# A change to a kernel

A Trainium2 kernel in raw Bass. Each change is traced through the code before it is run; then its result is given, and at the end why.

## The inputs

From the reference program:

~~~python
kernel_name = 'mk_decoder_preln_d1_seqx_r2_804d99'
~~~

The reference program's inputs, by name, type and shape:

~~~text
x: float32 [4, 1024, 512]
ctx_1024: float32 [4, 2048, 512]
L0_attn_q_heads: float32 [512, 512]
L0_attn_k_heads: float32 [512, 512]
L0_attn_v_heads: float32 [512, 512]
L0_attn_output_proj: float32 [512, 512]
L0_xattn_W_q: float32 [512, 512]
L0_xattn_W_k: float32 [512, 512]
L0_xattn_W_v: float32 [512, 512]
L0_xattn_W_o: float32 [512, 512]
L0_xattn_b_o: float32 [512]
L0_ffn_gate_W: float32 [512, 4]
L0_ffn_gate_b: float32 [4]
L0_ffn_W1: float32 [4, 512, 512]
L0_ffn_b1: float32 [4, 512]
L0_ffn_g1: float32 [4, 512]
L0_ffn_be1: float32 [4, 512]
L0_ffn_W2: float32 [4, 512, 512]
L0_ffn_b2: float32 [4, 512]
L0_ffn_g2: float32 [4, 512]
L0_ffn_be2: float32 [4, 512]
~~~

## The kernel

This version passes the check below. Parts that the changes do not touch are left out, as marked.

~~~python
import numpy as np
import concourse.bass as bass
import concourse.mybir as mybir
from contextlib import ExitStack
F32, F32R, BF16 = mybir.dt.float32, mybir.dt.float32r, mybir.dt.bfloat16
ACT = mybir.ActivationFunctionType
ALU = mybir.AluOpType
AX = mybir.AxisListType
P = 128
BATCH, SEQ, CTX = 4, 1024, 2048
D, HEADS, DK = 512, 16, 32
KT = D // P
HG = HEADS // 4
EXPERTS = 4
CH = 512
TPC = CH // P
EPS = 1e-5
MASKED = -2.0 ** 127
class Signal:
    def __init__(self, nc, ctx, name, per, credit=0, step=1):
        self.sem = nc.alloc_semaphore(name)
        self.per, self.credit, self.step = per, credit, step
    def give_credit(self, eng):
        eng.sem_inc(self.sem, self.credit * self.step)
    def at(self, it, n):
        return it * (self.per * self.step) + (n + self.credit) * self.step
def build_constants(nc, ident, ident_b, mask, neg_half):
    with ExitStack() as ctx:
        made = nc.alloc_semaphore("constants_made")
        block = ctx.enter_context(nc.Block())
        @block.gpsimd
        def _(pool):
            pool.memset(ident[:, :], 0.0).then_inc(made, 1)
            pool.memset(mask[:, :], 0.0).then_inc(made, 1)
            pool.memset(neg_half[:, :], -0.5).then_inc(made, 1)
            pool.memset(ident_b[:, :], 0.0).then_inc(made, 1)
            pool.wait_ge(made, 4)
            pool.affine_select(out=ident_b[:, :], in_=ident_b[:, :], compare_op=ALU.not_equal, fill=1.0,
                               base=0, pattern=[[-1, P]], channel_multiplier=1).then_inc(made, 1)
            pool.affine_select(out=ident[:, :], in_=ident[:, :], compare_op=ALU.not_equal, fill=1.0,
                               base=0, pattern=[[-1, P]], channel_multiplier=1).then_inc(made, 1)
            pool.affine_select(out=mask[:, :], in_=mask[:, :], compare_op=ALU.is_ge, fill=MASKED,
                               base=0, pattern=[[-1, P]], channel_multiplier=1).then_inc(made, 1)
            pool.wait_ge(made, 7)
def load_weights(nc, name, weights, hi, lo, ident):
    with ExitStack() as ctx:
        raw = ctx.enter_context(nc.sbuf_tensor(f"{name}_raw", [P, 2, KT, D], F32))
        turned = ctx.enter_context(nc.psum_tensor(f"{name}_turned", [P, KT, D], F32))
        loaded = [nc.alloc_semaphore(f"{name}_loaded{u}") for u in range(2)]
        turned_ready = nc.alloc_semaphore(f"{name}_turned")
        hi_ready = nc.alloc_semaphore(f"{name}_hi")
        lo_ready = nc.alloc_semaphore(f"{name}_lo")
        block = ctx.enter_context(nc.Block())
        @block.sync
        def _(sp):
            for n, (w, _) in enumerate(weights):
                if n >= 2:
                    sp.wait_ge(lo_ready, n - 1)
                sp.dma_start(raw[:, n % 2], w.rearrange("(k p) n -> p k n", p=P)).then_inc(loaded[n % 2], 16)
        @block.tensor
        def _(pe):
            done = 0
            for n, (_, transposed) in enumerate(weights):
                if not transposed:
                    continue
                pe.wait_ge(loaded[n % 2], 16 * (n // 2 + 1))
                if n:
                    pe.wait_ge(lo_ready, n)
                for k in range(KT):
                    for m in range(KT):
                        mm = nc.tensor.transpose(turned[:, k, m * P:(m + 1) * P],
                                                 raw[:, n % 2, m, k * P:(k + 1) * P], ident[:, :])
                done += 1
                mm.then_inc(turned_ready, 1)
# ... lines 75 to 81 left out
        def _(act):
            seen = 0
            for n in range(len(weights)):
                src, seen = source(act, n, seen)
                nc.scalar.activation(hi[:, n], src, ACT.Copy).then_inc(hi_ready, 1)
        @block.vector
        def _(dve):
            seen = 0
            for n in range(len(weights)):
                src, seen = source(dve, n, seen)
                dve.wait_ge(hi_ready, n + 1)
                nc.vector.tensor_tensor(lo[:, n], src, hi[:, n].bitcast(F32),
                                        ALU.subtract).then_inc(lo_ready, 1)
# ... lines 95 to 97 left out
        sb = lambda n, shape, dt=F32: ctx.enter_context(nc.sbuf_tensor(f"{name}_{n}", shape, dt))
        sig = lambda n, per, credit=0, step=1: Signal(nc, ctx, f"{name}_{n}", per, credit, step)
        w_hi = sb("w_hi", [P, len(weights), KT, D], F32R)
        w_lo = sb("w_lo", [P, len(weights), KT, D], F32R)
# ... lines 102 to 104 left out
        stats = sb("stats", [P, TPC, 6])
        mean_var = sb("mean_var", [P, TPC, 2])
        var_eps = sb("var_eps", [P, TPC])
        rstd = sb("rstd", [P, TPC])
# ... lines 109 to 113 left out
        turned = [ctx.enter_context(nc.psum_tensor(f"{name}_turned{n}", [P, KT, P], F32)) for n in range(2)]
        acc = [ctx.enter_context(nc.psum_tensor(f"{name}_acc{n}", [P, D], F32)) for n in range(4)]
        loaded = [sig(f"loaded{u}", chunks // 2, step=16) for u in range(2)]
        step = sig("dve_step", 3 * chunks)
        rooted = sig("rooted", chunks)
        waited = sig("waited", 1)
        normed = sig("normed", chunks, 2)
        turned_ready = sig("turned_ready", TPC * chunks, 8)
        hi_ready = sig("xt_hi_ready", TPC * chunks)
        lo_ready = sig("xt_lo_ready", TPC * chunks, 2)
# ... lines 124 to 129 left out
        stored = [sig(f"stored{s}", stores[s] * chunks, 4, step=16) for s in range(4)]
        block = ctx.enter_context(nc.Block())
# ... lines 132 to 171 left out
        def _(pool):
            if not norm:
                return
            def root(it, u):
                pool.wait_ge(step.sem, step.at(it, 3 * u + 3))
                pool.wait_ge(normed.sem, normed.at(it, u))
                nc.gpsimd.tensor_tensor(rstd[:, :], var_eps[:, :], neg_half[:, :], ALU.pow).then_inc(rooted.sem, 1)
            root(0, 0)
            root(0, 1)
            passes(pool, lambda it, u, more: root(it, u + 2) if more or u + 2 < chunks else None)
# ... lines 182 to 198 left out
            def normalise(it, u):
                dve.wait_ge(rooted.sem, rooted.at(it, u + 1))
                dve.wait_ge(turned_ready.sem, turned_ready.at(it, TPC * (u - 1)))
                for t in range(TPC):
                    last = nc.vector.tensor_scalar(x_n[:, u % 2, t, :], x_in[:, u % 2, t, :],
                                                   mean_var[:, t, 0:1], rstd[:, t:t + 1],
                                                   ALU.subtract, ALU.mult)
                last.then_inc(normed.sem, 1)
# ... lines 207 to 268 left out
            def turn(it, u, t):
                if t == 0 and norm:
                    pe.wait_ge(normed.sem, normed.at(it, u + 1))
                elif t == 0:
                    pe.wait_ge(loaded[u % 2].sem, loaded[u % 2].at(it, u // 2 + 1))
                pe.wait_ge(lo_ready.sem, lo_ready.at(it, TPC * u + t - 1))
                for k in range(KT):
                    mm = nc.tensor.transpose(turned[t % 2][:, k, :], x_n[:, u % 2, t, k * P:(k + 1) * P], ident[:, :])
                mm.then_inc(turned_ready.sem, 1)
# ... lines 278 to 301 left out
def attend(nc, name, q_parts, k_parts, v, out_t, keys, causal, ident, ident_b, mask):
    HALVES = keys // 1024
    QC = SEQ // 256
    steps = [(w, qc, half) for w in range(2) for qc in range(QC) for half in range(HALVES)]
    G = len(steps)
    NCH = 2 * QC
    SETS = keys // P
    PASSES = BATCH * HG // 2
    GROW, WEIGH, SPREAD, SPREAD_COPY = (1, 3, 4, 5) if HALVES == 2 else (0, 1, 2, 3)
    with ExitStack() as ctx:
        sb = lambda n, shape, dt=F32: ctx.enter_context(nc.sbuf_tensor(f"{name}_{n}", shape, dt))
        sig = lambda n, per, credit=0, step=1: Signal(nc, ctx, f"{name}_{n}", per, credit, step)
# ... lines 314 to 325 left out
        part = sb("part", [P, 2, HALVES, 256])
        mixed = sb("mixed", [P, 2, 256]) if HALVES == 2 else part[:, :, 0, :]
        scores = [ctx.enter_context(nc.psum_tensor(f"{name}_scores{n}", [P, 1024], F32)) for n in range(2)]
        turned = [ctx.enter_context(nc.psum_tensor(f"{name}_turned{n}", [P, 2, 256], F32)) for n in range(2)]
        out_ps = [ctx.enter_context(nc.psum_tensor(f"{name}_out{n}", [P, 2, 256], F32)) for n in range(2)]
# ... lines 331 to 340 left out
        loaded = [sig(f"loaded{w}", 8 + SETS // 8, step=16) for w in range(2)]
# ... lines 342 to 349 left out
        waited = sig("waited", 1)
# ... lines 351 to 356 left out
        stored = [sig(f"stored{c}", NCH // 2, 1, step=16) for c in range(2)]
        block = ctx.enter_context(nc.Block())
# ... lines 359 to 445 left out
            def turn(it, s, k):
                n = tiles_before(s) + k
                if k == 0:
                    pe.wait_ge(exped.sem, exped.at(it, 8 * (s + 1)))
                for a in range(2):
                    pe.wait_ge(copied[a].sem, copied[a].at(it, n))
                    for h in (2 * a, 2 * a + 1):
                        for t in range(first_query(s, k) // P, 2):
                            mm = nc.tensor.transpose(turned[a][:, h % 2, t * P:(t + 1) * P],
                                                     probs[:, s % 2, 4 * t + h, k * P:(k + 1) * P], ident[:, :])
                    mm.then_inc(turned_r[a].sem, 1)
# ... lines 457 to 594 left out
def project_out(nc, name, attn_t, weight, bias, residual, out, ident):
    with ExitStack() as ctx:
        sb = lambda n, shape, dt=F32: ctx.enter_context(nc.sbuf_tensor(f"{name}_{n}", shape, dt))
        sig = lambda n, per, credit=0, step=1: Signal(nc, ctx, f"{name}_{n}", per, credit, step)
        w_hi = sb("w_hi", [P, 1, KT, D], F32R)
        w_lo = sb("w_lo", [P, 1, KT, D], F32R)
# ... lines 601 to 605 left out
        row = sb("row", [P, D])
        y = sb("y", [P, 2, TPC, D])
        acc = [ctx.enter_context(nc.psum_tensor(f"{name}_acc{n}", [P, D], F32)) for n in range(4)]
        loaded = [sig(f"loaded{u}", 2, step=16) for u in range(2)]
        row_loaded = sig("row_loaded", 0)
        biased = sig("biased", 2)
        waited = sig("waited", 1)
        hi_ready = sig("a_hi_ready", 2)
        lo_ready = sig("a_lo_ready", 2, 2)
        acc_ready = sig("acc_ready", 8, 16)
        added = sig("added", 8, 16)
        stored = [sig(f"stored{u}", 1, 1, step=16) for u in range(2)]
        block = ctx.enter_context(nc.Block())
# ... lines 619 to 625 left out
        out_v = out.rearrange("(c t p) d -> c p t d", p=P, t=TPC)
# ... lines 627 to 650 left out
        def _(act):
            def split_hi(it, u):
                act.wait_ge(loaded[u % 2].sem, loaded[u % 2].at(it, 2 * (u // 2 + 1)))
                act.wait_ge(acc_ready.sem, acc_ready.at(it, 4 * (u - 1)))
                nc.scalar.activation(a_hi[:, u % 2], a_in[:, u % 2], ACT.Copy).then_inc(hi_ready.sem, 1)
            split_hi(0, 0)
            passes(act, lambda it, u, more: split_hi(it, u + 1) if more or u == 0 else None)
# ... lines 658 to 683 left out
        def _(pe):
            acc_ready.give_credit(pe)
            with pe.Fori(0, BATCH) as it:
                for u in range(2):
                    pe.wait_ge(lo_ready.sem, lo_ready.at(it, u + 1))
                    for t in range(TPC):
                        pe.wait_ge(added.sem, added.at(it, 4 * (u - 1) + t + 1))
                        i = 0
                        for a, w in ((a_hi, w_hi), (a_hi, w_lo), (a_lo, w_hi)):
                            for k in range(KT):
                                mm = nc.tensor.matmul(acc[t][:, :], a[:, u, k, t * P:(t + 1) * P], w[:, 0, k, :],
                                                      start=i == 0, stop=i == 11)
                                i += 1
                        mm.then_inc(acc_ready.sem, 1)
def route(nc, name, src, gate_w, gate_b, y_hi, y_lo, base, gates, ident, neg_half):
    with ExitStack() as ctx:
        sb = lambda n, shape, dt=F32: ctx.enter_context(nc.sbuf_tensor(f"{name}_{n}", shape, dt))
        sig = lambda n, per, credit=0, step=1: Signal(nc, ctx, f"{name}_{n}", per, credit, step)
# ... lines 702 to 708 left out
        stats = sb("stats", [P, TPC, 6])
        mean_var = sb("mean_var", [P, TPC, 2])
        var_eps = sb("var_eps", [P, TPC])
        rstd = sb("rstd", [P, TPC])
# ... lines 713 to 721 left out
        turned = [ctx.enter_context(nc.psum_tensor(f"{name}_turned{n}", [P, KT, P], F32)) for n in range(2)]
        g_ps = ctx.enter_context(nc.psum_tensor(f"{name}_g_ps", [P, CH], F32))
# ... lines 724 to 728 left out
        loaded = [sig(f"loaded{u}", 1, step=16) for u in range(2)]
        step = sig("dve_step", 2 * 12)
        rooted = sig("rooted", 2)
        waited = sig("waited", 1)
        normed = sig("normed", 2, 1)
        based = sig("based", 2, 2)
        turned_ready = sig("turned_ready", 2 * TPC, 8)
        hi_ready = sig("hi_ready", 2 * TPC)
        lo_ready = sig("lo_ready", 2 * TPC, 2)
        scored = sig("scored", 2, 2)
        rows = sig("rows", 2, 1)
# ... lines 740 to 743 left out
        stored = [sig(f"stored{u}", 2, 2, step=16) for u in range(2)]
        block = ctx.enter_context(nc.Block())
# ... lines 746 to 772 left out
        def _(pool):
# ... lines 774 to 776 left out
            pool.affine_select(out=earlier[:, :, :, :], in_=earlier[:, :, :, :], compare_op=ALU.is_gt, fill=0.0, base=0,
                               pattern=[[0, TPC], [1, EXPERTS], [-1, EXPERTS]], channel_multiplier=0).then_inc(earlier_made, 1)
            def root(it, u):
                pool.wait_ge(step.sem, step.at(it, 12 * u + 3))
                pool.wait_ge(normed.sem, normed.at(it, u))
                nc.gpsimd.tensor_tensor(rstd[:, :], var_eps[:, :], neg_half[:, :], ALU.pow).then_inc(rooted.sem, 1)
            def chunk(it, u, more):
                pool.wait_ge(normed.sem, normed.at(it, u + 1))
                nc.gpsimd.tensor_tensor(base[:, bass.ds(it * (2 * TPC) + TPC * u, TPC), :], x_in[:, u], x_n[:, u],
                                        ALU.add).then_inc(based.sem, 1)
# ... lines 787 to 792 left out
        def _(act):
            act.wait_ge(small, 32)
            nc.scalar.activation(gw_hi[:, :, :], gw[:, :, :], ACT.Copy).then_inc(gw_hi_ready, 1)
            rows.give_credit(act)
            with act.Fori(0, BATCH) as it:
                for u in range(2):
                    for t in range(TPC):
                        act.wait_ge(turned_ready.sem, turned_ready.at(it, TPC * u + t + 1))
                        if t == 0:
                            act.wait_ge(scored.sem, scored.at(it, u - 1))
                            act.wait_ge(stored[u].sem, stored[u].at(it, 0))
                        nc.scalar.activation(xt_hi[:, u, :, t * P:(t + 1) * P], turned[t % 2][:, :, :],
                                             ACT.Copy).then_inc(hi_ready.sem, 1)
                    act.wait_ge(scored.sem, scored.at(it, u + 1))
                    act.wait_ge(g_read.sem, g_read.at(it, u))
                    nc.scalar.activation(g_rows[:, :], g_ps[0:EXPERTS, :], ACT.Identity,
                                         bias=gb[:, 0:1]).then_inc(rows.sem, 1)
# ... lines 810 to 812 left out
        def _(dve):
# ... lines 814 to 817 left out
            nc.vector.tensor_tensor(gw_lo[:, :, :], gw[:, :, :], gw_hi[:, :, :].bitcast(F32), ALU.subtract).then_inc(gw_lo_ready, 1)
            lo_ready.give_credit(dve)
            g_read.give_credit(dve)
            def link(ins, it, n):
                ins.then_inc(step.sem, 1)
                dve.wait_ge(step.sem, step.at(it, n))
            def normalise(it, u):
                b = u % 2
                dve.wait_ge(loaded[b].sem, loaded[b].at(it, u // 2 + 1))
                for t in range(TPC):
                    last = nc.vector.bn_stats(stats[:, t, :], x_in[:, b, t, :])
                link(last, it, 12 * u + 1)
                dve.sem_inc(waited.sem, 1)
                for t in range(TPC):
                    last = nc.vector.bn_aggr(mean_var[:, t, :], stats[:, t, :])
                link(last, it, 12 * u + 2)
                link(nc.vector.tensor_scalar(var_eps[:, :], mean_var[:, :, 1], EPS, None, ALU.add), it, 12 * u + 3)
                dve.wait_ge(rooted.sem, rooted.at(it, u + 1))
                dve.wait_ge(turned_ready.sem, turned_ready.at(it, TPC * (u - 1)))
                dve.wait_ge(based.sem, based.at(it, u - 1))
                for t in range(TPC):
                    last = nc.vector.tensor_scalar(x_n[:, b, t, :], x_in[:, b, t, :], mean_var[:, t, 0:1],
                                                   rstd[:, t:t + 1], ALU.subtract, ALU.mult)
                last.then_inc(normed.sem, 1)
# ... lines 842 to 844 left out
            def chunk(it, u, more):
                for t in range(TPC):
                    dve.wait_ge(hi_ready.sem, hi_ready.at(it, TPC * u + t + 1))
                    nc.vector.tensor_tensor(xt_lo[:, u, :, t * P:(t + 1) * P], turned[t % 2][:, :, :],
                                            xt_hi[:, u, :, t * P:(t + 1) * P].bitcast(F32),
                                            ALU.subtract).then_inc(lo_ready.sem, 1)
                dve.wait_ge(g_turned.sem, g_turned.at(it, u + 1))
                nc.vector.tensor_copy(g[:, :, :], gt_ps[:, :, 0:EXPERTS]).then_inc(g_read.sem, 1)
# ... lines 853 to 857 left out
                nc.vector.tensor_tensor(e_g[:, :, :], g[:, :, :], top[:, :].unsqueeze(2).to_broadcast([P, TPC, EXPERTS]),
                                        ALU.subtract).then_inc(less_max.sem, 1)
# ... lines 860 to 870 left out
                    normalise(it, u + 1)
            normalise(0, 0)
            passes(dve, chunk)
        @block.tensor
        def _(pe):
            pe.wait_ge(gw_lo_ready, 1)
            turned_ready.give_credit(pe)
            scored.give_credit(pe)
            with pe.Fori(0, BATCH) as it:
                for u in range(2):
                    pe.wait_ge(normed.sem, normed.at(it, u + 1))
                    for t in range(TPC):
                        pe.wait_ge(lo_ready.sem, lo_ready.at(it, TPC * u + t - 1))
                        for k in range(KT):
                            mm = nc.tensor.transpose(turned[t % 2][:, k, :], x_n[:, u, t, k * P:(k + 1) * P], ident[:, :])
                        mm.then_inc(turned_ready.sem, 1)
                    pe.wait_ge(lo_ready.sem, lo_ready.at(it, TPC * (u + 1)))
                    pe.wait_ge(rows.sem, rows.at(it, u))
                    i = 0
                    for x_part, w_part in ((xt_hi, gw_hi), (xt_hi, gw_lo), (xt_lo, gw_hi)):
                        for k in range(KT):
                            mm = nc.tensor.matmul(g_ps[0:EXPERTS, :], w_part[:, k, :], x_part[:, u, k, :],
                                                  start=i == 0, stop=i == 11)
                            i += 1
                    mm.then_inc(scored.sem, 1)
                    pe.wait_ge(gw_lo_ready, 1)
                    pe.wait_ge(rows.sem, rows.at(it, u + 1))
                    pe.wait_ge(g_read.sem, g_read.at(it, u))
# ... lines 899 to 944 stand in the diff
        sb = lambda n, shape, dt=F32: ctx.enter_context(nc.sbuf_tensor(f"{name}_{n}", shape, dt))
# ... lines 946 to 951 stand in the diff
        yt_lo = sb("yt_lo", [P, 2, KT, TOK], F32R)
# ... lines 953 to 960 stand in the diff
        stats = sb("stats", [P, 2, TT, 6])
        mean_var = sb("mean_var", [P, 2, TT, 2])
        rstd = sb("rstd", [P, 2, TT])
        neg_mean = sb("neg_mean", [P, 2, TT])
        root = sb("root", [P, 2, TT])
        eps = sb("eps", [P, 1])
# ... lines 967 to 981 stand in the diff
        m2 = sig("m2_done", TT, 2 * TT)
        b2_added = sig("b2_added", TT, TT)
        norm2 = sig("norm2_step", 4)
        rooted = [sig(f"rooted{n}", 1) for n in range(2)]
        waited = sig("waited", 1)
        u2_ready = sig("u2_ready", TT, TT)
# ... lines 988 to 1043 stand in the diff
            m2.give_credit(pe)
            turned_ready.give_credit(pe)
            def product(acc, left_hi, left_lo, w, m, t):
                i = 0
                for left, right in ((left_hi, w_hi), (left_hi, w_lo), (left_lo, w_hi)):
                    for k in range(KT):
                        mm = nc.tensor.matmul(acc[:, :], left[:, k, t * P:(t + 1) * P], right[:, w, m, k, :],
# ... lines 1051 to 1172 stand in the diff
def build_decoder(nc, a, out):
    tokens = BATCH * SEQ
    dram = lambda n, shape, dt=F32: nc.dram_tensor(n, shape, dt).ap()
    x = a["x"].rearrange("b s d -> (b s) d")
    ctx_in = a["ctx_1024"].rearrange("b s d -> (b s) d")
    out_rows = out.rearrange("b s d -> (b s) d")
    BG = BATCH * HG
    scale = DK ** -0.5
    with ExitStack() as ctx:
        ident = ctx.enter_context(nc.sbuf_tensor("ident", [P, P], F32))
        ident_b = ctx.enter_context(nc.sbuf_tensor("ident_b", [P, P], BF16))
        mask = ctx.enter_context(nc.sbuf_tensor("mask", [P, P], BF16))
        neg_half = ctx.enter_context(nc.sbuf_tensor("neg_half", [P, TPC], F32))
        in_phase(nc, build_constants, ident, ident_b, mask, neg_half)
        q1 = [dram(f"q1_{n}", (BG, P, SEQ)) for n in ("hi", "lo")]
        k1 = [dram(f"k1_{n}", (BG, P, SEQ)) for n in ("hi", "lo")]
        v1 = dram("v1", (BG, SEQ, P), F32)
        attn1 = dram("attn1", (BG, P, SEQ), F32)
        x1 = dram("x1", (tokens, D), F32)
        q2 = [dram(f"q2_{n}", (BG, P, SEQ)) for n in ("hi", "lo")]
        k2 = [dram(f"k2_{n}", (BG, P, CTX)) for n in ("hi", "lo")]
        v2 = dram("v2", (BG, CTX, P), F32)
# ... lines 1195 to 1201 stand in the diff
        in_phase(nc, attend, "self", q1, k1, v1, attn1, SEQ, True, ident, ident_b, mask)
        in_phase(nc, project_out, "out1", attn1, (a["L0_attn_output_proj"], True), None, x, x1, ident)
        in_phase(nc, project, "q2", x1, 2, True, [(a["L0_xattn_W_q"], False)], [("T", q2[0], q2[1], scale)], ident, neg_half)
        in_phase(nc, project, "kv2", ctx_in, 4, False, [(a["L0_xattn_W_k"], False), (a["L0_xattn_W_v"], False)],
                [("T", k2[0], k2[1], 1.0), ("N", v2)], ident, neg_half)
        in_phase(nc, attend, "cross", q2, k2, v2, attn2, CTX, False, ident, ident_b, mask)
        in_phase(nc, project_out, "out2", attn2, (a["L0_xattn_W_o"], False), a["L0_xattn_b_o"], x1, x2, ident)
# ... lines 1209 to 1218 stand in the diff
        "L0_ffn_W2", "L0_ffn_b2", "L0_ffn_g2", "L0_ffn_be2"]
def kernel(**inputs):
    import concourse.bacc as bacc
    from concourse.bass_utils import run_bass_kernel_spmd
    nc = bacc.Bacc("TRN2", target_bir_lowering=False, num_devices=1)
    arrays, args = {}, {}
    for name in _INS:
        arr = np.ascontiguousarray(inputs[name])
        arrays[f"in_{name}"] = arr
        args[name] = nc.dram_tensor(f"in_{name}", arr.shape, mybir.dt.from_np(arr.dtype), kind="ExternalInput").ap()
    out = nc.dram_tensor("out", (BATCH, SEQ, D), F32, kind="ExternalOutput").ap()
    build_decoder(nc, args, out)
    return run_bass_kernel_spmd(nc, [arrays], core_ids=[0]).results[0]["out"]
~~~

## The check

Each version is built for the chip and then run in the instruction-level simulator with its race detector on. The run must end, and the outputs must be finite and agree with the reference within bounds. A version can fail by a data race, a semaphore race, a deadlock, NaN or inf, wrong values, a read of memory that it has not written, or a refusal by the build. The simulator fills memory that was never written with NaN and refuses most reads of bytes that still belong to an earlier tile.

## Change 1, to the kernel above

~~~diff
--- before.py
+++ after.py
@@ -899,46 +899,11 @@
                     for t in range(TPC):
                         mm = nc.tensor.transpose(gt_ps[:, t, 0:EXPERTS], g_rows[:, t * P:(t + 1) * P], ident[0:EXPERTS, 0:EXPERTS])
                     mm.then_inc(g_turned.sem, 1)
-def split_experts(nc, w1, w2, w_hi, w_lo):
-    with ExitStack() as ctx:
-        raw = ctx.enter_context(nc.sbuf_tensor("split_raw", [P, 2, KT, D], F32))
-        hi = ctx.enter_context(nc.sbuf_tensor("split_hi", [P, 2, KT, D], F32R))
-        lo = ctx.enter_context(nc.sbuf_tensor("split_lo", [P, 2, KT, D], F32R))
-        loaded = [nc.alloc_semaphore(f"split_loaded{u}") for u in range(2)]
-        stored = [nc.alloc_semaphore(f"split_stored{u}") for u in range(2)]
-        hi_ready = nc.alloc_semaphore("split_hi_ready")
-        lo_ready = nc.alloc_semaphore("split_lo_ready")
-        block = ctx.enter_context(nc.Block())
-        mats = [(w, e) for e in range(EXPERTS) for w in range(2)]
-        @block.sync
-        def _(sp):
-            for n, (w, e) in enumerate(mats):
-                if n >= 2:
-                    sp.wait_ge(lo_ready, n - 1)
-                sp.dma_start(raw[:, n % 2], (w1, w2)[w][e].rearrange("(k p) n -> p k n", p=P)).then_inc(loaded[n % 2], 16)
-        @block.gpsimd
-        def _(pool):
-            for n, (w, e) in enumerate(mats):
-                pool.wait_ge(lo_ready, n + 1)
-                for part, dst in ((hi, w_hi), (lo, w_lo)):
-                    pool.dma_start(dst[e, w].rearrange("(k p) n -> p k n", p=P), part[:, n % 2].bitcast(F32)).then_inc(stored[n % 2], 16)
-            for u in range(2):
-                pool.wait_ge(stored[u], 16 * len(mats))
-        @block.scalar
-        def _(act):
-            for n in range(len(mats)):
-                act.wait_ge(loaded[n % 2], 16 * (n // 2 + 1))
-                if n >= 2:
-                    act.wait_ge(stored[n % 2], 32 * (n // 2))
-                nc.scalar.activation(hi[:, n % 2], raw[:, n % 2], ACT.Copy).then_inc(hi_ready, 1)
-        @block.vector
-        def _(dve):
-            for n in range(len(mats)):
-                dve.wait_ge(hi_ready, n + 1)
-                nc.vector.tensor_tensor(lo[:, n % 2], raw[:, n % 2], hi[:, n % 2].bitcast(F32), ALU.subtract).then_inc(lo_ready, 1)
-def experts(nc, w_hi_d, w_lo_d, vectors, y_hi, y_lo, base, gates, out, ident):
+def experts(nc, w1, w2, vectors, y_hi, y_lo, base, gates, out, ident):
     TOK, TT = 256, 2
     CHUNKS = BATCH * SEQ // TOK
+    LOOPED = CHUNKS - 6
+    SPLIT = CHUNKS - 6
     b1, g1, be1, b2, g2, be2 = vectors
     name = "experts"
     with ExitStack() as ctx:
@@ -946,6 +911,7 @@
         sig = lambda n, per, credit=0, step=1: Signal(nc, ctx, f"{name}_{n}", per, credit, step)
         w_hi = sb("w_hi", [P, 2, 2, KT, D], F32R)
         w_lo = sb("w_lo", [P, 2, 2, KT, D], F32R)
+        raw = sb("raw", [P, KT // 2, D])
         rows = sb("rows", [P, 2, 4, D])
         cols = sb("cols", [P, 2, EXPERTS, KT])
         yt_hi = sb("yt_hi", [P, 2, KT, TOK], F32R)
@@ -953,8 +919,8 @@
         t1 = sb("t1", [P, TT, D])
         u1 = sb("u1", [P, TT, D])
         relu = sb("relu", [P, KT, TOK])
-        ht_hi = sb("ht_hi", [P, KT, TOK], F32R)
-        ht_lo = sb("ht_lo", [P, KT, TOK], F32R)
+        ht_hi = sb("ht_hi", [P, 2, KT, TOK], F32R)
+        ht_lo = sb("ht_lo", [P, 2, KT, TOK], F32R)
         t2 = sb("t2", [P, TT, D])
         u2 = sb("u2", [P, TT, D])
         v2 = sb("v2", [P, TT, D])
@@ -967,15 +933,21 @@
         acc1 = [ctx.enter_context(nc.psum_tensor(f"{name}_acc1_{n}", [P, D], F32)) for n in range(TT)]
         acc2 = [ctx.enter_context(nc.psum_tensor(f"{name}_acc2_{n}", [P, D], F32)) for n in range(TT)]
         turned = [ctx.enter_context(nc.psum_tensor(f"{name}_turned{n}", [P, 2, TOK], F32)) for n in range(2)]
-        weights_in = [nc.alloc_semaphore(f"{name}_weights_in{w}") for w in range(2)]
+        first_raw = [raw, v2, u2, t2]
+        first_in = [nc.alloc_semaphore(f"{name}_first_in{n}") for n in range(4)]
+        half_in = nc.alloc_semaphore(f"{name}_half_in")
+        half_hi = nc.alloc_semaphore(f"{name}_half_hi")
+        half_lo = nc.alloc_semaphore(f"{name}_half_lo")
+        rows_in = nc.alloc_semaphore(f"{name}_rows_in")
         cols_in = nc.alloc_semaphore(f"{name}_cols_in")
+        eps_made = nc.alloc_semaphore(f"{name}_eps_made")
+        stored = nc.alloc_semaphore(f"{name}_stored")
         y_in = [Signal(nc, ctx, f"{name}_y_in{u}", 2, 0, 16) for u in range(2)]
         m1 = sig("m1_done", TT, 2 * TT)
         b1_added = sig("b1_added", TT, TT)
         norm1 = sig("norm1_step", 4)
-        u1_ready = sig("u1_ready", TT)
+        u1_ready = sig("u1_ready", TT, TT)
         turned_ready = sig("turned_ready", 2, 2)
-        relu_ready = sig("relu_ready", 1)
         relu_banks = sig("relu_banks", 2, 2)
         hi_ready = sig("hi_ready", 1)
         lo_ready = sig("lo_ready", 1, 1)
@@ -988,56 +960,73 @@
         g2_done = sig("g2_done", TT, TT)
         v2_ready = sig("v2_ready", TT)
         added = sig("added", TT, TT)
-        stored = nc.alloc_semaphore(f"{name}_stored")
         block = ctx.enter_context(nc.Block())
-        def chunks(eng, first, step, last_step):
-            with eng.Fori(0, CHUNKS // 2 - 1) as i:
+        def steps(eng, e, step):
+            with eng.Fori(0, LOOPED // 2) as i:
                 for u in range(2):
-                    step(i * 2 + (first + u), i * 2 + u, u, i + first // 2, True)
-            i = CHUNKS // 2 - 1
-            for u in range(2):
-                step(first + 2 * i + u, 2 * i + u, u, i + first // 2, u == 0)
+                    step(i * 2 + (e * CHUNKS + u), i * 2 + u, u, i + e * CHUNKS // 2)
+            for c in range(LOOPED, CHUNKS):
+                step(e * CHUNKS + c, c, c % 2, (e * CHUNKS + c) // 2)
+        def expert_of(e, c, ahead):
+            if isinstance(c, int) and c + ahead >= CHUNKS:
+                return e + 1 if e + 1 < EXPERTS else None
+            return e
+        def begins(c, ahead):
+            return isinstance(c, int) and c + ahead == CHUNKS
+        def half_of(e, c):
+            return c - SPLIT if isinstance(c, int) and e + 1 < EXPERTS and 0 <= c - SPLIT < 4 else None
+        def half_rows(e, half):
+            return (w1, w2)[half // 2][e, half % 2 * D // 2:(half % 2 + 1) * D // 2].rearrange("(k p) n -> p k n", p=P)
+        def half_slot(w, e, half):
+            k0 = half % 2 * KT // 2
+            return w[:, e % 2, half // 2, k0:k0 + KT // 2]
         @block.sync
         def _(sp):
+            def load_row(e, n):
+                if e >= 2:
+                    sp.wait_ge(added.sem, added.at((e - 1) * CHUNKS, 0))
+                sp.dma_start(rows[:, e % 2, n, :], (b1, b2, g2, be2)[n][e:e + 1, :].to_broadcast([P, D])).then_inc(rows_in, 16)
+            def load_y(lin, c, u):
+                sp.wait_ge(m1.sem, m1.at(lin, -TT))
+                for part, dst in ((y_hi, yt_hi), (y_lo, yt_lo)):
+                    sp.dma_start(dst[:, u].bitcast(F32), part.rearrange("k p (c t) -> c p k t", t=TOK)[c]).then_inc(y_in[u].sem, 16)
+            for half in range(4):
+                sp.dma_start(first_raw[half][:, :, :], half_rows(0, half)).then_inc(first_in[half], 16)
+                if half == 1:
+                    load_y(0, 0, 0)
+            load_row(0, 0)
             for n, vec in enumerate((g1, be1)):
                 sp.dma_start(cols[:, n], vec.rearrange("e (k p) -> p e k", p=P),
                              allow_slow_non_contiguous=True).then_inc(cols_in, 16)
-            def load_expert(e):
-                w = e % 2
-                if e >= 2:
-                    sp.wait_ge(added.sem, added.at((e - 1) * CHUNKS, 0))
-                for part, dst in ((w_hi_d, w_hi), (w_lo_d, w_lo)):
-                    for m in range(2):
-                        sp.dma_start(dst[:, w, m].bitcast(F32), part[e, m].rearrange("(k p) n -> p k n", p=P)).then_inc(weights_in[w], 16)
-                for n, vec in enumerate((b1, b2, g2, be2)):
-                    sp.dma_start(rows[:, w, n, :], vec[e:e + 1, :].to_broadcast([P, D])).then_inc(weights_in[w], 16)
-            load_expert(0)
+            for n in range(1, 4):
+                load_row(0, n)
             for e in range(EXPERTS):
-                if e == 0:
-                    load_expert(1)
-                def load_y(lin, c, u, pair, more):
-                    sp.wait_ge(m1.sem, m1.at(lin, -TT))
-                    for part, dst in ((y_hi, yt_hi), (y_lo, yt_lo)):
-                        sp.dma_start(dst[:, u].bitcast(F32), part.rearrange("k p (c t) -> c p k t", t=TOK)[c]).then_inc(y_in[u].sem, 16)
-                    if e == EXPERTS - 1:
-                        return
-                chunks(sp, e * CHUNKS, load_y, None)
-                if 1 <= e < EXPERTS - 1:
-                    load_expert(e + 1)
+                for c in range(6):
+                    if (e, c) != (0, 0):
+                        load_y(e * CHUNKS + c, c, c % 2)
+                    if e + 1 < EXPERTS and c >= 2:
+                        load_row(e + 1, c - 2)
+                with sp.Fori(0, (CHUNKS - 6) // 2) as i:
+                    for u in range(2):
+                        load_y(i * 2 + (e * CHUNKS + 6 + u), i * 2 + (6 + u), u)
         @block.gpsimd
         def _(pool):
             g2_done.give_credit(pool)
             out_v = out.rearrange("(c t p) d -> c p t d", p=P, t=TT)
             for e in range(EXPERTS):
-                w = e % 2
-                def scale_shift(lin, c, u, pair, more):
+                pool.wait_ge(rows_in, 64 * (e + 1))
+                def step(lin, c, u, pair):
                     for t in range(TT):
                         pool.wait_ge(u2_ready.sem, u2_ready.at(lin, t + 1))
                         pool.wait_ge(added.sem, added.at(lin, t + 1 - TT))
-                        nc.gpsimd.tensor_tensor(v2[:, t], u2[:, t], rows[:, w, 2], ALU.mult).then_inc(g2_done.sem, 1)
+                        nc.gpsimd.tensor_tensor(v2[:, t], u2[:, t], rows[:, e % 2, 2], ALU.mult).then_inc(g2_done.sem, 1)
                         pool.wait_ge(g2_done.sem, g2_done.at(lin, t + 1))
-                        nc.gpsimd.tensor_tensor(v2[:, t], v2[:, t], rows[:, w, 3], ALU.add).then_inc(v2_ready.sem, 1)
-                chunks(pool, e * CHUNKS, scale_shift, None)
+                        nc.gpsimd.tensor_tensor(v2[:, t], v2[:, t], rows[:, e % 2, 3], ALU.add).then_inc(v2_ready.sem, 1)
+                    if e == EXPERTS - 1:
+                        pool.wait_ge(added.sem, added.at(lin, TT))
+                        pool.dma_start(out_v[c], base[:, bass.ds(c * TT, TT), :]).then_inc(stored, 16)
+                steps(pool, e, step)
+            pool.wait_ge(stored, 16 * CHUNKS)
         @block.tensor
         def _(pe):
             m1.give_credit(pe)
@@ -1051,122 +1040,173 @@
                                               start=i == 0, stop=i == 11)
                         i += 1
                 return mm
+            def first_products(e, lin, u, pair):
+                pe.wait_ge(y_in[u].sem, y_in[u].at(pair, 2))
+                for t in range(TT):
+                    pe.wait_ge(b1_added.sem, b1_added.at(lin, t + 1 - TT))
+                    product(acc1[t], yt_hi[:, u], yt_lo[:, u], e % 2, 0, t).then_inc(m1.sem, 1)
+            def second_products(e, lin, u):
+                pe.wait_ge(lo_ready.sem, lo_ready.at(lin, 1))
+                for t in range(TT):
+                    pe.wait_ge(b2_added.sem, b2_added.at(lin, t + 1 - TT))
+                    product(acc2[t], ht_hi[:, u], ht_lo[:, u], e % 2, 1, t).then_inc(m2.sem, 1)
+            def turn(lin):
+                for a in range(2):
+                    pe.wait_ge(u1_ready.sem, u1_ready.at(lin, TT))
+                    pe.wait_ge(relu_banks.sem, relu_banks.at(lin, a - 1))
+                    for k in (2 * a, 2 * a + 1):
+                        for t in range(TT):
+                            mm = nc.tensor.transpose(turned[a][:, k % 2, t * P:(t + 1) * P],
+                                                     u1[:, t, k * P:(k + 1) * P], ident[:, :])
+                    mm.then_inc(turned_ready.sem, 1)
+            pe.wait_ge(half_lo, 2)
+            first_products(0, 0, 0, 0)
+            turn(0)
+            first_products(0, 1, 1, 0)
             for e in range(EXPERTS):
-                w = e % 2
-                pe.wait_ge(weights_in[w], 16 * 8 * (e // 2 + 1))
-                def first_products(lin, u, pair):
-                    pe.wait_ge(y_in[u].sem, y_in[u].at(pair, 2))
-                    for t in range(TT):
-                        pe.wait_ge(b1_added.sem, b1_added.at(lin, t + 1 - TT))
-                        product(acc1[t], yt_hi[:, u], yt_lo[:, u], w, 0, t).then_inc(m1.sem, 1)
-                def step(lin, c, u, pair, more):
-                    for a in range(2):
-                        pe.wait_ge(u1_ready.sem, u1_ready.at(lin, TT))
-                        pe.wait_ge(relu_banks.sem, relu_banks.at(lin, a - 1))
-                        for k in (2 * a, 2 * a + 1):
-                            for t in range(TT):
-                                mm = nc.tensor.transpose(turned[a][:, k % 2, t * P:(t + 1) * P],
-                                                         u1[:, t, k * P:(k + 1) * P], ident[:, :])
-                        mm.then_inc(turned_ready.sem, 1)
-                    if more:
-                        first_products(lin + 1, 1 - u, pair + (1 if u == 1 else 0))
-                    pe.wait_ge(lo_ready.sem, lo_ready.at(lin, 1))
-                    for t in range(TT):
-                        pe.wait_ge(b2_added.sem, b2_added.at(lin, t + 1 - TT))
-                        product(acc2[t], ht_hi, ht_lo, w, 1, t).then_inc(m2.sem, 1)
-                first_products(e * CHUNKS, 0, e * CHUNKS // 2)
-                chunks(pe, e * CHUNKS, step, None)
+                pe.wait_ge(half_lo, 4 * e + 4)
+                def step(lin, c, u, pair):
+                    if expert_of(e, c, 1) is not None:
+                        turn(lin + 1)
+                    if begins(c, 2) and e + 1 < EXPERTS:
+                        pe.wait_ge(half_lo, 4 * e + 6)
+                    if expert_of(e, c, 2) is not None:
+                        first_products(expert_of(e, c, 2), lin + 2, u, pair + 1)
+                    second_products(e, lin, u)
+                steps(pe, e, step)
         @block.scalar
         def _(act):
-            act.wait_ge(cols_in, 33)
+            act.wait_ge(cols_in, 32)
+            act.wait_ge(eps_made, 1)
             relu_banks.give_credit(act)
+            u1_ready.give_credit(act)
             u2_ready.give_credit(act)
+            def half_high(e, half, src, loaded, value):
+                act.wait_ge(loaded, value)
+                if e >= 2:
+                    act.wait_ge(m2.sem, m2.at((e - 1) * CHUNKS, 0))
+                nc.scalar.activation(half_slot(w_hi, e, half), src[:, :, :], ACT.Copy).then_inc(half_hi, 1)
+            def normalise(lin, n, src, dst, norm, ready):
+                act.wait_ge(norm.sem, norm.at(lin, 2))
+                nc.scalar.activation(root[:, n, :], mean_var[:, n, :, 1], ACT.Sqrt, bias=eps[:, 0:1]).then_inc(rooted[n].sem, 1)
+                act.wait_ge(norm.sem, norm.at(lin, 4))
+                for t in range(TT):
+                    nc.scalar.activation(dst[:, t], src[:, t], ACT.Identity, scale=rstd[:, n, t:t + 1],
+                                         bias=neg_mean[:, n, t:t + 1]).then_inc(ready.sem, 1)
+            def normalise_first(lin):
+                act.wait_ge(turned_ready.sem, turned_ready.at(lin, 0))
+                normalise(lin, 0, t1, u1, norm1, u1_ready)
+            def rectify(e, lin, u):
+                act.wait_ge(lo_ready.sem, lo_ready.at(lin, 0))
+                for k in range(KT):
+                    if k % 2 == 0:
+                        act.wait_ge(turned_ready.sem, turned_ready.at(lin, k // 2 + 1))
+                    ins = nc.scalar.activation(relu[:, k, :], turned[k // 2][:, k % 2, :], ACT.Relu,
+                                               scale=cols[:, 0, e, k:k + 1], bias=cols[:, 1, e, k:k + 1])
+                    if k % 2:
+                        ins.then_inc(relu_banks.sem, 1)
+                act.wait_ge(relu_banks.sem, relu_banks.at(lin, 2))
+                act.wait_ge(m2.sem, m2.at(lin, -TT))
+                nc.scalar.activation(ht_hi[:, u], relu[:, :, :], ACT.Copy).then_inc(hi_ready.sem, 1)
+            half_high(0, 0, first_raw[0], first_in[0], 16)
+            half_high(0, 1, first_raw[1], first_in[1], 16)
+            normalise_first(0)
+            rectify(0, 0, 0)
+            half_high(0, 2, first_raw[2], first_in[2], 16)
+            half_high(0, 3, first_raw[3], first_in[3], 16)
+            normalise_first(1)
+            rectify(0, 1, 1)
+            normalise_first(2)
             for e in range(EXPERTS):
-                def normalise(lin, n, src, dst, norm, ready):
-                    act.wait_ge(norm.sem, norm.at(lin, 2))
-                    nc.scalar.activation(root[:, n, :], mean_var[:, n, :, 1], ACT.Sqrt, bias=eps[:, 0:1]).then_inc(rooted[n].sem, 1)
-                    act.wait_ge(norm.sem, norm.at(lin, 4))
-                    for t in range(TT):
-                        nc.scalar.activation(dst[:, t], src[:, t], ACT.Identity, scale=rstd[:, n, t:t + 1],
-                                             bias=neg_mean[:, n, t:t + 1]).then_inc(ready.sem, 1)
-                def norm_first(lin):
-                    act.wait_ge(turned_ready.sem, turned_ready.at(lin, 0))
-                    normalise(lin, 0, t1, u1, norm1, u1_ready)
-                def step(lin, c, u, pair, more):
-                    act.wait_ge(lo_ready.sem, lo_ready.at(lin, 0))
-                    for k in range(KT):
-                        if k % 2 == 0:
-                            act.wait_ge(turned_ready.sem, turned_ready.at(lin, k // 2 + 1))
-                        ins = nc.scalar.activation(relu[:, k, :], turned[k // 2][:, k % 2, :], ACT.Relu,
-                                                   scale=cols[:, 0, e, k:k + 1], bias=cols[:, 1, e, k:k + 1])
-                        if k % 2:
-                            ins.then_inc(relu_banks.sem, 1)
-                    act.wait_ge(relu_banks.sem, relu_banks.at(lin, 2))
-                    act.wait_ge(m2.sem, m2.at(lin, 0))
-                    nc.scalar.activation(ht_hi[:, :, :], relu[:, :, :], ACT.Copy).then_inc(hi_ready.sem, 1)
-                    if more:
-                        norm_first(lin + 1)
+                def step(lin, c, u, pair):
+                    half = half_of(e, c)
+                    if half is not None:
+                        act.wait_ge(half_lo, 4 * (e + 1) + half)
+                        act.dma_start(raw[:, :, :], half_rows(e + 1, half)).then_inc(half_in, 16)
+                    if expert_of(e, c, 2) is not None:
+                        rectify(expert_of(e, c, 2), lin + 2, u)
                     act.wait_ge(g2_done.sem, g2_done.at(lin, 0))
                     normalise(lin, 1, t2, u2, norm2, u2_ready)
-                norm_first(e * CHUNKS)
-                chunks(act, e * CHUNKS, step, None)
+                    if expert_of(e, c, 3) is not None:
+                        normalise_first(lin + 3)
+                    if half is not None:
+                        half_high(e + 1, half, raw, half_in, 16 * (4 * e + half + 1))
+                steps(act, e, step)
         @block.vector
         def _(dve):
-            nc.vector.memset(eps[:, :], EPS).then_inc(cols_in, 1)
+            nc.vector.memset(eps[:, :], EPS).then_inc(eps_made, 1)
             b1_added.give_credit(dve)
             b2_added.give_credit(dve)
             lo_ready.give_credit(dve)
             added.give_credit(dve)
+            def half_low(e, half, src):
+                dve.wait_ge(half_hi, 4 * e + half + 1)
+                nc.vector.tensor_tensor(half_slot(w_lo, e, half), src[:, :, :], half_slot(w_hi, e, half).bitcast(F32),
+                                        ALU.subtract).then_inc(half_lo, 1)
+            def moments(lin, n, acc, row, t_sb, done, added_row, norm):
+                for t in range(TT):
+                    dve.wait_ge(done.sem, done.at(lin, t + 1))
+                    nc.vector.tensor_tensor(t_sb[:, t], acc[t][:, :], row, ALU.add).then_inc(added_row.sem, 1)
+                for t in range(TT):
+                    dve.wait_ge(added_row.sem, added_row.at(lin, t + 1))
+                    last = nc.vector.bn_stats(stats[:, n, t, :], t_sb[:, t])
+                last.then_inc(norm.sem, 1)
+                dve.wait_ge(norm.sem, norm.at(lin, 1))
+                dve.sem_inc(waited.sem, 1)
+                for t in range(TT):
+                    last = nc.vector.bn_aggr(mean_var[:, n, t, :], stats[:, n, t, :])
+                last.then_inc(norm.sem, 1)
+                dve.wait_ge(norm.sem, norm.at(lin, 2))
+            def scales(lin, n, norm):
+                dve.wait_ge(rooted[n].sem, rooted[n].at(lin, 1))
+                nc.vector.reciprocal(rstd[:, n, :], root[:, n, :]).then_inc(norm.sem, 1)
+                dve.wait_ge(norm.sem, norm.at(lin, 3))
+                nc.vector.scalar_tensor_tensor(neg_mean[:, n, :], mean_var[:, n, :, 0], -1.0, rstd[:, n, :],
+                                               ALU.mult, ALU.mult).then_inc(norm.sem, 1)
+            def moments_first(e, lin):
+                dve.wait_ge(u1_ready.sem, u1_ready.at(lin, 0))
+                moments(lin, 0, acc1, rows[:, e % 2, 0], t1, m1, b1_added, norm1)
+            def moments_second(e, lin):
+                dve.wait_ge(u2_ready.sem, u2_ready.at(lin, 0))
+                moments(lin, 1, acc2, rows[:, e % 2, 1], t2, m2, b2_added, norm2)
+            def split_low(lin, u):
+                dve.wait_ge(hi_ready.sem, hi_ready.at(lin, 1))
+                nc.vector.tensor_tensor(ht_lo[:, u], relu[:, :, :], ht_hi[:, u].bitcast(F32),
+                                        ALU.subtract).then_inc(lo_ready.sem, 1)
+            half_low(0, 0, first_raw[0])
+            half_low(0, 1, first_raw[1])
+            dve.wait_ge(rows_in, 64)
+            moments_first(0, 0)
+            scales(0, 0, norm1)
+            split_low(0, 0)
+            half_low(0, 2, first_raw[2])
+            half_low(0, 3, first_raw[3])
+            moments_first(0, 1)
+            scales(1, 0, norm1)
+            split_low(1, 1)
+            moments_first(0, 2)
+            scales(2, 0, norm1)
+            moments_second(0, 0)
             for e in range(EXPERTS):
-                w = e % 2
-                dve.wait_ge(weights_in[w], 16 * 8 * (e // 2 + 1))
-                def statistics(lin, n, acc, row, t_sb, done, added_row, norm, ready):
-                    for t in range(TT):
-                        dve.wait_ge(done.sem, done.at(lin, t + 1))
-                        nc.vector.tensor_tensor(t_sb[:, t], acc[t][:, :], rows[:, w, row], ALU.add).then_inc(added_row.sem, 1)
-                    for t in range(TT):
-                        dve.wait_ge(added_row.sem, added_row.at(lin, t + 1))
-                        last = nc.vector.bn_stats(stats[:, n, t, :], t_sb[:, t])
-                    last.then_inc(norm.sem, 1)
-                    dve.wait_ge(norm.sem, norm.at(lin, 1))
-                    dve.sem_inc(waited.sem, 1)
-                    for t in range(TT):
-                        last = nc.vector.bn_aggr(mean_var[:, n, t, :], stats[:, n, t, :])
-                    last.then_inc(norm.sem, 1)
-                    dve.wait_ge(norm.sem, norm.at(lin, 2))
-                    dve.wait_ge(rooted[n].sem, rooted[n].at(lin, 1))
-                    nc.vector.reciprocal(rstd[:, n, :], root[:, n, :]).then_inc(norm.sem, 1)
-                    dve.wait_ge(norm.sem, norm.at(lin, 3))
-                    nc.vector.scalar_tensor_tensor(neg_mean[:, n, :], mean_var[:, n, :, 0], -1.0, rstd[:, n, :],
-                                                   ALU.mult, ALU.mult).then_inc(norm.sem, 1)
-                def stats_first(lin):
-                    dve.wait_ge(u1_ready.sem, u1_ready.at(lin, 0))
-                    statistics(lin, 0, acc1, 0, t1, m1, b1_added, norm1, u1_ready)
-                def step(lin, c, u, pair, more):
-                    dve.wait_ge(hi_ready.sem, hi_ready.at(lin, 1))
-                    nc.vector.tensor_tensor(ht_lo[:, :, :], relu[:, :, :], ht_hi[:, :, :].bitcast(F32),
-                                            ALU.subtract).then_inc(lo_ready.sem, 1)
-                    if more:
-                        stats_first(lin + 1)
-                    dve.wait_ge(u2_ready.sem, u2_ready.at(lin, 0))
-                    statistics(lin, 1, acc2, 1, t2, m2, b2_added, norm2, u2_ready)
+                def step(lin, c, u, pair):
+                    if expert_of(e, c, 2) is not None:
+                        split_low(lin + 2, u)
+                    scales(lin, 1, norm2)
+                    if begins(c, 3) and e + 1 < EXPERTS:
+                        dve.wait_ge(rows_in, 64 * (e + 2))
+                    if expert_of(e, c, 3) is not None:
+                        moments_first(expert_of(e, c, 3), lin + 3)
+                        scales(lin + 3, 0, norm1)
+                    if expert_of(e, c, 1) is not None:
+                        moments_second(expert_of(e, c, 1), lin + 1)
                     for t in range(TT):
                         dve.wait_ge(v2_ready.sem, v2_ready.at(lin, t + 1))
                         tile = base[:, bass.ds(c * TT + t, 1), :].rearrange("p o d -> p (o d)")
                         gate = gates[:, bass.ds(c * TT + t, 1), e:e + 1].rearrange("p o d -> p (o d)")
                         nc.vector.scalar_tensor_tensor(tile, v2[:, t], gate, tile, ALU.mult, ALU.add).then_inc(added.sem, 1)
-                stats_first(e * CHUNKS)
-                chunks(dve, e * CHUNKS, step, None)
-def store_out(nc, base, out):
-    with ExitStack() as ctx:
-        stored = nc.alloc_semaphore("out_stored")
-        block = ctx.enter_context(nc.Block())
-        @block.sync
-        def _(sp):
-            v = out.rearrange("(n p) d -> p n d", p=P)
-            for n in range(8):
-                sp.dma_start(v[:, 4 * n:4 * n + 4], base[:, 4 * n:4 * n + 4]).then_inc(stored, 16)
-            sp.wait_ge(stored, 128)
+                    if half_of(e, c) is not None:
+                        half_low(e + 1, half_of(e, c), raw)
+                steps(dve, e, step)
 def in_phase(nc, phase, *args):
     with nc.cleanup_on_exit():
         phase(nc, *args)
@@ -1195,7 +1235,6 @@
         attn2 = dram("attn2", (BG, P, SEQ), F32)
         x2 = dram("x2", (tokens, D), F32)
         y = [dram(f"y_{n}", (KT, P, tokens)) for n in ("hi", "lo")]
-        we = [dram(f"we_{n}", (EXPERTS, 2, D, D)) for n in ("hi", "lo")]
         in_phase(nc, project, "qkv1", x, 2, True,
                 [(a["L0_attn_q_heads"], True), (a["L0_attn_k_heads"], True), (a["L0_attn_v_heads"], True)],
                 [("T", q1[0], q1[1], scale), ("T", k1[0], k1[1], 1.0), ("N", v1)], ident, neg_half)
@@ -1209,10 +1248,8 @@
         base = ctx.enter_context(nc.sbuf_tensor("base", [P, tokens // P, D], F32))
         gates = ctx.enter_context(nc.sbuf_tensor("gates", [P, tokens // P, EXPERTS], F32))
         in_phase(nc, route, "route", x2, a["L0_ffn_gate_W"], a["L0_ffn_gate_b"], y[0], y[1], base, gates, ident, neg_half)
-        in_phase(nc, split_experts, a["L0_ffn_W1"], a["L0_ffn_W2"], we[0], we[1])
-        in_phase(nc, experts, we[0], we[1], [a["L0_ffn_" + n] for n in ("b1", "g1", "be1", "b2", "g2", "be2")],
+        in_phase(nc, experts, a["L0_ffn_W1"], a["L0_ffn_W2"], [a["L0_ffn_" + n] for n in ("b1", "g1", "be1", "b2", "g2", "be2")],
                 y[0], y[1], base, gates, out_rows, ident)
-        in_phase(nc, store_out, base, out_rows)
 _INS = ["x", "ctx_1024", "L0_attn_q_heads", "L0_attn_k_heads", "L0_attn_v_heads", "L0_attn_output_proj",
         "L0_xattn_W_q", "L0_xattn_W_k", "L0_xattn_W_v", "L0_xattn_W_o", "L0_xattn_b_o",
         "L0_ffn_gate_W", "L0_ffn_gate_b", "L0_ffn_W1", "L0_ffn_b1", "L0_ffn_g1", "L0_ffn_be1",
~~~

### Trace

1. Inventory of the diff.
   - `split_experts` goes, with `w_hi_d`, `w_lo_d` and its semaphores. `experts` now takes `w1, w2`.
   - `LOOPED = 10` and `SPLIT = 10` are new, as CHUNKS = 16.
   - `raw` is new; `ht_hi` and `ht_lo` double.
   - `first_raw`, `first_in`, `half_in`, `half_hi`, `half_lo`, `rows_in` and `eps_made` are new. `u1_ready` gains credit 2 and `relu_ready` goes.
   - `chunks` becomes `steps`, with the helpers `expert_of`, `begins`, `half_of`, `half_rows` and `half_slot`.
   - SP loads halves, rows and y. Pool also stores `out`. PE, ACT and DVE get a pipeline with prologues.
   - `store_out` and DRAM `we` go.

2. Space, in bytes per partition.
   - `base` 65536, `w_hi`+`w_lo` 65536, `raw` 4096, `rows` 16384, `yt` pair 16384, `t1`+`u1` 8192, `relu` 4096, `ht` pair 16384, `t2`+`u2`+`v2` 12288. Sum 208896.
   - `gates` 512, `ident` 512, `ident_b` 256, `mask` 256, `neg_half` 16, `cols` 128, small statistics about 180. Total about 210756.
   - The Trainium skill's SBUF page gives about 208 KiB usable, 212992 bytes. About 2.2 KB stays free. PSUM is unchanged at six banks.

3. Slices. `half % 2 * KT // 2` is 0 or 2; `half % 2 * D // 2` is 0 or 256. The 256 rows become k = 2, matching `k0:k0 + KT // 2` and `product`'s `right[:, w, m, k, :]`. `raw`, `v2`, `u2` and `t2` are all [P, 2, 512]. Shapes agree.

4. Are the borrowed `v2`, `u2`, `t2` overwritten early? `t2` is first written by DVE's `moments_second(0, 0)`, after `half_low(0, 3, ...)`, which itself waited `half_hi` 4. `u2` is written by ACT only after norm2 of chunk 0, which follows that. `v2` follows `u2_ready`. The chain `half_hi` → `half_low` → PE's wait for `half_lo` 4 → `m2`, awaited in `moments_second` before its write, closes this.

5. Weight slot reuse. For e = 2, `act.wait_ge(m2.sem, m2.at((e - 1) * CHUNKS, 0))` is 16·2+4 = 36: credit 4 plus 32 from expert 0. PE issues expert 0's last first products before its last second products, and the TensorE page says matmuls complete in program order. `w_lo` is covered through `half_hi`. PE waits `half_lo` 2, then 4; at c = 14 of e = 0 it waits 6, and 8 at the start of e = 1. Each matches the halves required.

6. `raw` ring of one. At c = 10, e = 0, ACT waits `half_lo` 4, loads, then waits `half_in` 16. At c = 11 it waits `half_lo` 5, made by DVE at the end of c = 10. DVE's c = 10 work needs PE steps up to 11, whose `u1` for chunk 12 came from ACT step 9. No cycle, and only one DMA is in flight on `half_in`.

7. Pipeline progress, middle step lin = 6. PE: turn(7), first(8), second(6). ACT: rectify(8), normalise(6), normalise_first(9). DVE: split_low(8), scales(6), moments_first(9), moments_second(7). turn(8) is PE step 7 and needs u1(8) from ACT step 5. first(9) is PE step 7 and needs b1_added(8) from DVE step 5. second(7) needs lo_ready(7) from DVE step 5. All earlier. In the prologue, turn(1), first(2) and second(0) sit in PE step 0, which needs only `half_lo` 4 and u1(1). The tail c = 13..15 of e = 3 drops lin+3, lin+2 and lin+1 on all engines alike.

8. Buffer reuse. `ht_hi[:, u]` for lin waits `m2.at(lin, -TT)` = 2·lin+2, which is credit 4 plus chunks through lin−2. `relu` waits `lo_ready.at(lin, 0)`. `t1` waits `u1_ready.at(lin, 0)` = 2·lin+2, i.e. chunk lin−1 written, and the credit is given in ACT. `turned[a]` waits `relu_banks.at(lin, a - 1)` = 2·lin+a+1, the previous read of that bank. These hold.

9. Output. Pool waits `added.at(lin, TT)` before `pool.dma_start(out_v[c], ...)`; `stored` is awaited at its full total 256. Base tiles of expert 3 are final then.

10. SP blocking at a row load. For e' = 1, c = 2 SP issues `load_y` for chunk 18 first, then waits `added.at(16, 0)`. DVE step 15 needs first(18) and second(16), both in PE step 16, and these need y only up to 18. No deadlock. Both rows slots' readers are behind `added`.

11. `rows_in` is one semaphore for all experts. Can `dve.wait_ge(rows_in, 64)` or Pool's `rows_in` 64 be met by expert 1's rows? SP issues load_row(0, 0..3), then load_y(1) with m1 ≥ 1·2+2 = 4 (the credit alone), then load_y(2) with m1 ≥ 2·2+2 = 6, then `load_row(e + 1, c - 2)` = load_row(1, 0) at c = 2.
    - m1 = 6 is credit 4 plus the two products of chunk 0. Those wait `half_lo` 2, `y_in[0]` 32 and b1_added, at(0, 1−2) = 1 and at(0, 2−2) = 2, both covered by credit 2. None touches `rows_in`.
    - So load_row(1, 0) may be issued while expert 0's rows are in flight and before DVE or Pool has passed 64.

12. Is there a closing order by queue? The DMA page says completion on an issuing engine's queue is not FIFO, and that two in-flight DMAs sharing a semaphore can fill each other's count. Three rows of expert 0 plus row (1, 0) also give 64, with one of rows (0, 1..3) missing. DVE later reads `rows[:, 0, 1]` for `b2`, and Pool reads rows 2 and 3. Nothing printed orders row (1, 0) behind either wait.

13. Does it persist? load_row(1, 1) follows m1 ≥ 8, i.e. first(1), which waited b1_added from `moments_first(0, 0)`, after DVE's 64. From there rows are ordered. load_row(2, ·) waits `added`, after DVE's wait for 128. For DVE's wait, only the c = 2 load is exposed.

14. Other shared DMA counts: `first_in` is four separate semaphores; `cols_in` is awaited at its total 32; `y_in[u]` has its previous pair consumed through m1 before reuse.

15. Weighing. Arithmetic, space, liveness and reuse hold. The one fault is `rows_in`: a wait for 64 that expert 1's first row can help meet. In likely timing the rows land long before the first products finish, so values would be right, but a detector that reasons by order would report the wait. The forecast is a semaphore race, with doubt only over whether the detector treats one queue's DMAs as ordered.

Verdict before the run: it fails with a semaphore race (chance of passing: 40 in 100).

### Result

The version failed with a semaphore race.

~~~text
SemaphoreRace: SP (I-20021) increments semaphore 107:experts_rows_in from 64 to 80 and is not ordered after Pool (I-20261)'s wait for it >= 64, which can be met by SP (I-20012) (incremented it to 32), SP (I-20013) (incremented it to 48), SP (I-20014) (incremented it to 64) and also by SP (I-20013) (incremented it to 48), SP (I-20014) (incremented it to 64) and this update: on hardware the wait may pass after either.
~~~

## Trying a fix

Steps 11 to 13 found this fault. In the message, SP (I-20021) is load_row(1, 0), raising experts_rows_in from 64 to 80; Pool (I-20261) waits for 64, expert 0's rows. One repair is separate counts for experts in flight together: one semaphore per rows slot.

~~~diff
--- before.py
+++ after.py
@@ -939,5 +939,5 @@
         half_hi = nc.alloc_semaphore(f"{name}_half_hi")
         half_lo = nc.alloc_semaphore(f"{name}_half_lo")
-        rows_in = nc.alloc_semaphore(f"{name}_rows_in")
+        rows_in = [nc.alloc_semaphore(f"{name}_rows_in{n}") for n in range(2)]
         cols_in = nc.alloc_semaphore(f"{name}_cols_in")
         eps_made = nc.alloc_semaphore(f"{name}_eps_made")
@@ -986,5 +986,5 @@
                 if e >= 2:
                     sp.wait_ge(added.sem, added.at((e - 1) * CHUNKS, 0))
-                sp.dma_start(rows[:, e % 2, n, :], (b1, b2, g2, be2)[n][e:e + 1, :].to_broadcast([P, D])).then_inc(rows_in, 16)
+                sp.dma_start(rows[:, e % 2, n, :], (b1, b2, g2, be2)[n][e:e + 1, :].to_broadcast([P, D])).then_inc(rows_in[e % 2], 16)
             def load_y(lin, c, u):
                 sp.wait_ge(m1.sem, m1.at(lin, -TT))
@@ -1015,5 +1015,5 @@
             out_v = out.rearrange("(c t p) d -> c p t d", p=P, t=TT)
             for e in range(EXPERTS):
-                pool.wait_ge(rows_in, 64 * (e + 1))
+                pool.wait_ge(rows_in[e % 2], 64 * (e // 2 + 1))
                 def step(lin, c, u, pair):
                     for t in range(TT):
@@ -1176,5 +1176,5 @@
             half_low(0, 0, first_raw[0])
             half_low(0, 1, first_raw[1])
-            dve.wait_ge(rows_in, 64)
+            dve.wait_ge(rows_in[0], 64)
             moments_first(0, 0)
             scales(0, 0, norm1)
@@ -1194,5 +1194,5 @@
                     scales(lin, 1, norm2)
                     if begins(c, 3) and e + 1 < EXPERTS:
-                        dve.wait_ge(rows_in, 64 * (e + 2))
+                        dve.wait_ge(rows_in[(e + 1) % 2], 64 * ((e + 1) // 2 + 1))
                     if expert_of(e, c, 3) is not None:
                         moments_first(expert_of(e, c, 3), lin + 3)
~~~

Experts 0 and 1 now count apart, each to 64. Experts 2 and 3 raise the same semaphores to 128, but their loads wait for `added`, which follows both the DVE wait and, through `v2_ready`, the Pool wait for the earlier expert. No wait is added, so no new cycle arises, and SBUF use is unchanged. One more semaphore is allocated. The remaining risk is a second fault in the new pipeline that the first one hid. Chance of passing: 87 in 100.

The patched version passed the check.

The pass confirms that counting `rows_in` per slot removes the race; the patched version was not run on a chip. The patch cures the fault: each later load on a semaphore now follows both engines' waits for the earlier total. It adds no wait and gives up no part of the change.

## Why change 1 failed

The deciding rule is in the Trainium skill's DMA page: in-flight DMAs on one semaphore can fill each other's count. An uncounted increment must be ordered after the wait or after the counted ones. On a chip DVE's or Pool's wait could pass before a row of slot 0 lands; no chip run shows this. Before the change, `weights_in[w]` kept the two slots' counts apart.

The trace in hindsight. The forecast was right, and steps 11 and 12 decided it.

Step 7 is false in "needs only `half_lo` 4 and u1(1)". PE step 0 also waits for `relu_banks` 3 and 4, `y_in[0]` 64, `b1_added` 5 and 6, and `lo_ready` 2.

The result settles step 15's doubt for this case: the detector does not treat the increments of one queue's in-flight DMAs on one semaphore as ordered.

To carry over. When row loads for successive experts share one DMA semaphore, check, for each engine's wait for the earlier total, that each later load is ordered after that wait or after the increments that it counted. Issue from one queue does not by itself order the increments of two in-flight DMAs on one semaphore.
